# A change to a kernel

A Trainium2 kernel in raw Bass. Each change is traced through the code before it is run; then its result is given, and at the end why.

## The inputs

From the reference program:

~~~python
kernel_name = 'mk_gnn_resnorm_d2_gnn_r16_10d177'
~~~

The reference program's inputs, by name, type and shape:

~~~text
x: float32 [6250, 128]
src: int32 [206250]
dst: int32 [206250]
edge_type_4: int32 [206250]
edge_weight: float32 [206250]
L0_gnn_W1: float32 [4, 128, 128]
L0_gnn_b1: float32 [128]
L0_gnn_W2: float32 [4, 128, 128]
L0_gnn_b2: float32 [128]
L0_gnn_W3: float32 [4, 128, 128]
L0_gnn_b3: float32 [128]
L1_gnn_W: float32 [128, 128]
L1_gnn_att_src: float32 [2, 64]
L1_gnn_att_dst: float32 [2, 64]
L1_gnn_bias: float32 [128]
~~~

## The kernel

This version passes the check below. Parts that the changes do not touch are left out, as marked.

~~~python
from contextlib import ExitStack
import concourse.bass as bass
from concourse import mybir
F32, BF16 = mybir.dt.float32, mybir.dt.bfloat16
I32, U32, U16 = mybir.dt.int32, mybir.dt.uint32, mybir.dt.uint16
ALU = mybir.AluOpType
ACT = mybir.ActivationFunctionType
AX = mybir.AxisListType
P = 128
N_NODES, D, N_EDGES, N_TYPES, HEADS = 6250, 128, 206250, 4, 2
HC = D // HEADS
NB = -(-N_NODES // P)
# ... lines 13 to 18 left out
HIST = 26
BW = NB + 1
PARTS = 4
MARK = 1 << 13
GROUPS = [slice(g * 8, min((g + 1) * 8, SPAN)) for g in range(4)]
HALVES = [slice(0, 16), slice(16, SPAN)]
# ... lines 25 to 38 left out
ROW = HEADS * (HC + 1) + HEADS
GAT_W = ROW + HEADS
C = 7
CHUNKS = [slice(c * C, (c + 1) * C) for c in range(NB // C)]
# ... lines 43 to 57 left out
GP = 4
SLOT_SHIFT = (GP * D).bit_length() - 1
# ... lines 60 to 62 left out
ADDS = GRP.steps + 1
DONE_FROM = (3 * CSTEPS + CCOLS) // GP
BATCHES = [range(0, 1)] + [range(n + 1, n + 1 + GP) for n in range(0, NB - 1, GP)]
NBATCH = len(BATCHES)
# ... lines 67 to 73 left out
assert GP * (DONE_FROM + 1) == 3 * CSTEPS + CCOLS + 1 and DONE_FROM + NBATCH < GRP.steps and NB % GP == 1
# ... lines 75 to 81 left out
    def at(self, lag, times=1, plus=0):
        c = (self.base + lag) * times + plus
        return c if self.i is None else self.i * (self.plan.ring * times) + c
# ... lines 85 to 87 left out
def run_steps(eng, plan, behind, ahead, body, last=0):
# ... lines 89 to 97 left out
def wait_apart(eng, sem, value, count):
    eng.wait_ge(sem, value)
    eng.sem_inc(count, 1)
# ... lines 101 to 111 left out
def gnn_kernel(nc, x, src, dst, etype, weight, w1, b1, w2, b2, w3, b3, w_gat, att_src, att_dst,
               bias_gat, out):
    ctx = ExitStack()
    with ctx:
        def sb(name, shape, dt=F32, scope=ctx):
            return scope.enter_context(nc.sbuf_tensor(name, shape, dt))
# ... lines 118 to 120 left out
        counted = nc.dram_tensor("counted", [P, 1], F32).ap()
        by_dst = [nc.dram_tensor(f"by_dst_{n}", [EDGES_PAD + GAT.tiles * P, 1], dt).ap()
                  for n, dt in (("src", I32), ("dst", F32))]
        gcn_tables = [nc.dram_tensor(f"gcn_table{n}", [NB * P * N_TYPES, D], F32).ap() for n in range(2)]
        gat_table = nc.dram_tensor("gat_table", [NB * P + 1, ROW], F32).ap()
        iota = sb("iota", [P, P])
        iota_b = sb("iota_b", [P, P], BF16)
        ident = sb("ident", [P, P])
        ident_b = sb("ident_b", [P, P], BF16)
        before_b = sb("before_b", [P, P], BF16)
        ones_b = sb("ones_b", [P, P], BF16)
        before = sb("before", [P, P])
        ones = sb("ones", [P, P])
        zeros = sb("zeros", [P, NBINS], BF16)
        w_all = sb("w_all", [P, 3, N_TYPES * D])
        w_att = sb("w_att", [P, D])
        w_row = sb("w_row", [P, GAT_W])
        first_idx = sb("first_idx", [P, TURN], U32)
        first_sel = sb("first_sel", [RB, TURN])
        pad_row = sb("pad_row", [1, ROW])
        att_tmp = sb("att_tmp", [P, 2, D])
        bias = sb("bias", [P, 4, D])
        att = sb("att", [P, 2, D])
        inv_deg = sb("inv_deg", [P, NB])
        deg_mask = sb("deg_mask", [P, NB])
        falls_i = sb("falls_i", [1, 1], I32)
        gcn_at = sb("gcn_at", [33, ALL_GROUPS, GP + 1], I32)
        gat_block = sb("gat_block", [1, GAT.groups], I32)
        gat_at = sb("gat_at", [1, GAT.groups, 2], I32)
        gat_need = sb("gat_need", [1, GAT_GROUPS], I32)
        gat_base = sb("gat_base", [P, GAT.groups])
        xs = sb("xs", [P, NB, D])
        nodeT = sb("nodeT", [P, GP, P])
        node = nodeT[:, 2:GP, :]
        rows = sb("rows", [P, 4, N_TYPES * D])
        tile_col = sb("tile_col", [RB, CH * 4])
        iota_n = sb("iota_n", [P, CSTEPS])
        sort = ExitStack()
        src_i = sb("src_i", [P, COLS], I32, sort)
        w_f = sb("w_f", [P, COLS], F32, sort)
        dst_f = sb("dst_f", [P, COLS], F32, sort)
        src_hi = sb("src_hi", [P, COLS, 2], BF16, sort)
        dst_hi = sb("dst_hi", [P, COLS, 2], BF16, sort)
        vals = sb("vals", [P, PARTS, COLS], BF16, sort)
        step_no = sb("step_no", [RB, CH * 4], F32, sort)
        dst_next = sb("dst_next", [P, 1], I32, sort)
        pads = [sb(f"pads{n}", [P, GAT.tiles], dt, sort) for n, dt in (("src", I32), ("dst", F32))]
        falls = sb("falls", [P, 4], F32, sort)
# ... lines 169 to 218 left out
        others = sb("others", [P, 2, P], F32, tail)
        below = sb("below", [P, P], F32, tail)
        base = sb("base", [P, 2], F32, tail)
        at_stage = sb("at_stage", [P, SPAN], U32, tail)
        rec_stage = sb("rec_stage", [P, SPAN, PARTS], BF16, tail)
        pair_stage = [sb(f"pair_stage{n}", [P, SPAN], dt, tail)
                      for n, dt in (("src", I32), ("dst", F32))]
        tail.close()
        sort.close()
        loaded = ExitStack()
        sel = sb("sel", [RB, CH * 4, CCOLS], F32, loaded)
        loaded.close()
        acc_all = sb("acc", [P, NB + GP - 1, GAT_W])
        acc = acc_all[:, 0:NB, :]
        loaded = ExitStack()
        tiles = sb("tiles", [RB, CH * 4, P * PARTS], BF16, loaded)
        field = sb("field", [RB, 2, 3, 4 * P], F32, loaded)
        part_u = sb("part_u", [RB, 3, 4 * P], U16, loaded)
        loaded.close()
        z = sb("z", [P, NB, D])
        part_0 = sb("part_0", [RB, P], U16)
        stats = sb("stats", [P, NB, 6])
        mv = sb("mv", [P, NB, 2])
        src_plane = sb("src_plane", [P, GAT_GROUPS * GAT.tiles], I32)
        gcn_scope = ExitStack()
        rec_idx = sb("rec_idx", [P, CH * CCOLS], U32, gcn_scope)
        rec_lo = sb("rec_lo", [P, SLOT_TILES], F32, gcn_scope)
        rec_w = sb("rec_w", [P, SLOT_TILES], F32, gcn_scope)
        g_rows = sb("g_rows", [P, RING, D], F32, gcn_scope)
        listing = ExitStack()
        row_no = sb("row_no", [33, CSTEPS], F32, listing)
        row_i = sb("row_i", [33, CSTEPS], I32, listing)
        place_no = sb("place_no", [33, 2, CSTEPS], F32, listing)
        listing.close()
        g_hot = sb("g_hot", [P, 3, GP, P], F32, gcn_scope)
        gcn_scope.close()
        T, R = GAT.tiles, GAT.ring
        e_dst = sb("e_dst", [P, R, T])
        a_lo = sb("a_lo", [P, R, T])
        a_roll = sb("a_roll", [P, ROLL, T, ROW])
        a_rows = sb("a_rows", [P, R, T, ROW])
        a_miss = sb("a_miss", [P, 4, T, P], BF16)
        a_hot = sb("a_hot", [P, R, T, P])
        a_cand = sb("a_cand", [P, 2, HEADS, T, P])
        a_hotT = sb("a_hotT", [P, 2, T, P])
        a_msg = sb("a_msg", [P, 2, T, HEADS * (HC + 1)])
# ... lines 265 to 277 left out
        s_in = {n: sem(f"s_in_{n}") for n in ("src", "dst", "type", "weight", "x", "w", "bias", "next")}
# ... lines 279 to 297 left out
        s_land, s_ghot, s_gpe, s_gadd = (sem(n) for n in ("s_land", "s_ghot", "s_gpe", "s_gadd"))
        s_z = [sem(f"s_z{l}") for l in range(4)]
        s_tT = sem("s_tT")
        s_tc = sem("s_tc")
# ... lines 302 to 304 left out
        s_ln, s_ln2 = sem("s_ln"), sem("s_ln2")
# ... lines 306 to 326 left out
        acc_v = acc[:, :, 0:HEADS * (HC + 1)].rearrange("p b (h c) -> p b h c", h=HEADS)
        def sums_of(j):
            return bank[(2, 3, 5)[j % 3]]
        def spread(ap, shape):
            return ap.to_broadcast(shape)
        def product_bank(b):
            return bank[(1, 6, 7)[b % 3]][:, :]
        def turned(n):
            width = len(BATCHES[n])
            return nodeT[:, 0:width, :].rearrange("p b e -> p (b e)"), bank[4][:, 0:width * P]
        def turns(layer, n):
            return NB + (layer - 1) * NBATCH + n
# ... lines 339 to 346 left out
        def _(sp):
# ... lines 348 to 366 left out
            for l, b in enumerate((b1, b2, b3, bias_gat)):
                sp.dma_start(bias[:, l, :], b.partition_broadcast(P)).then_inc(s_in["bias"], 16)
            for l, a in enumerate((att_src, att_dst)):
                sp.dma_start(att[:, l, :], a.rearrange("h c -> (h c)").partition_broadcast(P)
                             ).then_inc(s_in["bias"], 16)
# ... lines 372 to 388 left out
            def write_table(layer, table):
                for b in range(NB):
                    k = b % 4
                    sp.wait_ge(s_tr, layer * NB + b + 1)
                    width = table.shape[1]
# ... lines 394 to 413 left out
            for c, cs in enumerate(CHUNKS):
                sp.wait_ge(s_one, c + 1)
                sp.dma_start(gat_table[0:NB * P, :].rearrange("(b p) w -> p b w", p=P)[:, cs, :], acc[:, cs, 0:ROW]
                             ).then_inc(s_gtw, 16)
            dst_groups = by_dst[1][0:EDGES_PAD, 0].rearrange("(g p t) -> p g t", p=P, t=T)
            def body(q):
                if q.live(2):
# ... lines 421 to 423 left out
                    sp.dma_start(e_dst[:, q.slot(2), :].unsqueeze(1), dst_groups[:, bass.ds(group, 1), :]
                                 ).then_inc(s_el[q.slot(2)], 16)
                if q.live(0):
# ... lines 427 to 431 left out
                    sp.dma_start(a_rows[:, q.slot(0), :, :].rearrange("p t k -> p (t k)").unsqueeze(1),
# ... lines 433 to 435 left out
            for c, cs in enumerate(CHUNKS):
                sp.wait_ge(s_fin, c + 1)
                if c == len(CHUNKS) - 1:
                    sp.wait_ge(s_last, 1)
                full = min(cs.stop, FULL)
                sp.dma_start(out[cs.start * P:full * P, :].rearrange("(b p) f -> p b f", p=P),
                             xs[:, cs.start:full, :]).then_inc(s_out, 16)
            sp.dma_start(out[FULL * P:, :], xs[0:REST, FULL, :]).then_inc(s_out, 16)
            sp.wait_ge(s_out, 16 * (len(CHUNKS) + 1))
        @block.gpsimd
        def _(pool):
# ... lines 447 to 478 left out
            def place_all(first_op, key, cols, starts_at):
# ... lines 480 to 493 left out
                with pool.Fori(0, BW) as i:
# ... lines 495 to 511 left out
                    done(nc.gpsimd.tensor_tensor(others[:, 1, :], others[:, 0, :], below[:, :], ALU.mult), i)
# ... lines 513 to 520 left out
                    done(nc.gpsimd.tensor_tensor(got[:, :], got[:, :], mine[:, 0:width], ALU.mult), i)
# ... lines 522 to 532 left out
            with pool.If(fell < 1):
                pool.sem_inc(s_paired, 1)
            with pool.Else():
# ... lines 536 to 546 left out
                for c in range(CH):
                    cols = slice(c * CCOLS, (c + 1) * CCOLS)
# ... lines 549 to 561 left out
                place_all(ops, dst_hi[:, :, 0], slice(0, COLS), None)
# ... lines 563 to 576 left out
                pool.sem_inc(s_paired, 1)
            def pass_landed(layer, n):
# ... lines 579 to 581 left out
                pool.sem_inc(s_land, tiles_n)
# ... lines 583 to 611 left out
            for c, cs in enumerate(CHUNKS):
                pool.wait_ge(s_tr, 3 * NB + (c + 1) * C)
                nc.gpsimd.memset(acc_v[:, cs, :, HC:], 1.0).then_inc(s_one, 1)
            pool.wait_ge(s_gtw, 16 * (len(CHUNKS) + 1))
# ... lines 616 to 632 left out
        def _(act):
# ... lines 634 to 636 left out
            nc.scalar.copy(dst_hi[:, :, :], spread(tmp_f[:, :].bitcast(I32).unsqueeze(2), two)).then_inc(s_wide, 1)
            act.wait_ge(s_key, 2)
            nc.scalar.copy(src_hi[:, :, :], spread(src_lo[:, :].unsqueeze(2), two)).then_inc(s_wide, 1)
            act.wait_ge(s_wide, 2)
            for c in range(CH):
                cols = slice(c * CCOLS, (c + 1) * CCOLS)
                for b in range(1, BW + 1):
# ... lines 644 to 646 left out
                    nc.scalar.activation(vals[:, n % 2, 0:CCOLS], src_hi[:, cols, 0], ACT.Relu,
                                         bias=iota[:, b:b + 1], scale=-1.0,
                                         accum_out=fewer[:, c, b + 1:b + 2]).then_inc(s_fewer, 1)
            act.wait_ge(s_sqrt, 1)
            nc.scalar.sqrt(inv_deg[:, :], inv_deg[:, :]).then_inc(s_sqrt, 1)
            act.wait_ge(s_z[0], 1)
            act.wait_ge(s_in["x"], 32)
            def span_body(q):
                if q.live(-1):
                    act.wait_ge(s_sums, q.at(-1, 2, 2))
                    nc.scalar.copy(packed[:, :], bank[4][:, 0:PARTS * BW]).then_inc(s_packed, 1)
                if of_block(q, -2):
# ... lines 659 to 662 left out
                    nc.scalar.activation(rows[:, q.slot(-2), :], bank[5][:, :], ACT.Copy,
                                         scale=inv_deg[:, bass.ds(b, 1)]).then_inc(s_tr, 1)
                if q.live(2):
# ... lines 666 to 668 left out
                    for g, cs in enumerate(GROUPS):
                        act.wait_ge(s_lower, q.at(2, len(GROUPS), g + 1))
                        n = cs.stop - cs.start
                        nc.scalar.copy(ranked[:, w, cs, :].rearrange("p c b -> p (c b)"),
                                       bank[g][:, 0:n * BW]).then_inc(s_ranked, 1)
                if q.live(1):
# ... lines 675 to 680 left out
                    nc.scalar.copy(val2[:, w, :, :, :],
                                   spread(vals[:, :, span].rearrange("p v c -> p c v").unsqueeze(3),
                                          [P, SPAN, PARTS, 2])).then_inc(s_val2, 1)
                if q.live(-1):
                    act.wait_ge(s_turned, q.at(-1, 1, 1))
                    if q.live(-5):
                        act.wait_ge(s_wrote, q.at(-5, 16, 16))
                    nc.scalar.copy(run[:, q.slot(-1), :].rearrange("p (e k) -> p k e", k=PARTS),
                                   bank[7][0:BW, :].rearrange("p (k e) -> p k e", k=PARTS)
                                   ).then_inc(s_run, 1)
                if of_block(q, -1):
                    act.wait_ge(s_tT, q.at(-1, 1, 1))
                    nc.scalar.copy(nodeT[:, q.slot(-1) % 2, :], bank[6][:, P:2 * P]).then_inc(s_tc, 1)
                if of_block(q, 0):
                    nc.scalar.copy(node[:, q.slot(0) % 2, :].unsqueeze(1), xs[:, bass.ds(q.at(0), 1), :]
                                   ).then_inc(s_node, 1)
            run_steps(act, SORT, 6, 3, span_body)
            for c in range(CH):
                steps = slice(c * CSTEPS, (c + 1) * CSTEPS)
                for n, plane in ((1, rec_lo), (2, rec_w)):
                    act.wait_ge(s_flip, 3 * c + n + 1)
# ... lines 702 to 711 stand in the diff
                    nc.scalar.copy(acc[:, b, :], product_bank(b)[:, 0:GAT_W]).then_inc(s_tr, 1)
            def end_layer(layer):
                def rows_of(n):
                    for b in BATCHES[n]:
                        act.wait_ge(s_tm, (layer + 1) * NB + b + 1)
                        act.wait_ge(s_tw[b % 4], 16 * (tw_before(layer + 1, b % 4) + b // 4))
                        nc.scalar.activation(rows[:, b % 4, :], product_bank(b), ACT.Copy,
                                             scale=inv_deg[:, b:b + 1]).then_inc(s_tr, 1)
# ... lines 720 to 731 stand in the diff
                                                        scale=mv[:, b, 1:2], bias=mv[:, b, 0:1])
                        last.then_inc(s_added, 1)
            for layer in range(3):
                end_layer(layer)
            def body(q):
                if q.live(2):
                    act.wait_ge(sa["max"], q.at(2, 1, 1))
                    nc.scalar.activation(a_hotT[:, q.slot(2) % 2, :, :], wide[:, q.slot(2) % 2, 0, :, :],
                                         ACT.Identity, bias=1.0, scale=1.0 / BIG).then_inc(sa["hotT"], 1)
                if q.live(4):
                    j, w = q.slot(4), q.slot(4) % 2
                    act.wait_ge(sa["miss"], q.at(4, 1, 1))
                    nc.scalar.activation(a_hot[:, j, :, :], a_miss[:, j % 4, :, :], ACT.Identity,
                                         bias=1.0, scale=-1.0)
                    if q.live(2):
                        act.wait_ge(sa["T"], q.at(2, 1, 1))
                    act.wait_ge(s_ag[j], q.landed(4))
                    for t in range(T):
                        for h in range(HEADS):
                            last = nc.scalar.activation(
                                a_cand[:, w, h, t, :], a_miss[:, j % 4, t, :], ACT.Identity, scale=-BIG,
                                bias=a_rows[:, j, t, ROW - HEADS + h:ROW - HEADS + h + 1])
                    last.then_inc(sa["cand"], 1)
                if q.live(2):
                    act.wait_ge(sa["m4"], q.at(2, 1, 1))
                    nc.scalar.activation(a_scale[:, q.slot(2), :], a_drop[:, q.slot(2), :], ACT.Exp
                                         ).then_inc(sa["scale"], 1)
                if q.live(0):
                    act.wait_ge(sa["e3"], q.at(0, 1, 1))
                    if q.live(-1):
                        act.wait_ge(sa["msg"], q.at(-1, 1, 1))
                    nc.scalar.activation(p_ps[:, q.slot(0), :, :], a_l[:, q.slot(0), :, :], ACT.Exp
                                         ).then_inc(sa["p"], 1)
            run_steps(act, GAT, 2, 5, body)
            act.wait_ge(s_den, 1)
            for c in DIVIDED:
                for b in range(c * C, (c + 1) * C):
                    for h in range(HEADS):
                        half = acc_v[:, b, h, 0:HC]
                        last = nc.scalar.activation(half, half, ACT.Copy, scale=z[:, b, h:h + 1])
# ... lines 772 to 778 stand in the diff
                        last = nc.scalar.activation(xs[:, b, :], xs[:, b, :], ACT.Identity,
                                                    scale=mv[:, b, 1:2], bias=mv[:, b, 0:1])
                    last.then_inc(s_fin, 1)
        @block.tensor
        def _(pe):
            pe.wait_ge(s_const, 2)
            pe.wait_ge(s_hot, 1)
            nc.tensor.matmul(bank[1][:, 256:256 + BW], lo_hot[:, 0, 0, :], zeros[:, 0:BW],
                             start=True, stop=False).then_inc(s_cnt, 1)
            with pe.Fori(0, COLS // (2 * HIST)) as i:
                for h in range(2):
                    pe.wait_ge(s_hot, i * 2 + h + 1)
                    for c in range(HIST):
                        last = nc.tensor.matmul(bank[1][:, 256:256 + BW], lo_hot[:, h, c, :],
                                                hi_hot[:, h, c, :], start=False, stop=False,
)
                    last.then_inc(s_cnt, 1)
            nc.tensor.matmul(bank[1][:, 256:256 + BW], lo_hot[:, 0, 0, :], zeros[:, 0:BW],
                             start=False, stop=True).then_inc(s_cnt, 1)
            pe.wait_ge(s_plan, 1)
# ... lines 799 to 842 left out
            def body(q):
                if q.live(3):
# ... lines 845 to 847 left out
                    if of_block(q, -2):
                        pe.wait_ge(s_tc, q.at(-2, 1, 1))
# ... lines 850 to 852 left out
                if q.live(2):
                    pe.wait_ge(s_first, q.at(2, 1, 1))
                    for g, cs in enumerate(GROUPS):
                        if q.live(1):
                            pe.wait_ge(s_ranked, q.at(1, len(GROUPS), g + 1))
                        n = cs.stop - cs.start
                        flat = bank[g][:, 0:n * BW]
                        nc.tensor.matmul(flat, before_b[:, :],
                                         hot[:, q.slot(2), cs, :].rearrange("p c b -> p (c b)"),
                                         start=True, stop=False)
                        for i, c in enumerate(range(cs.start, cs.stop)):
                            last = nc.tensor.matmul(bank[g][:, i * BW:(i + 1) * BW],
                                                    starts[:, q.slot(2) % 2, c:c + 1].to_broadcast([BW, P]),
                                                    ident_b[0:BW, 0:BW], start=False,
                                                    stop=(c == cs.stop - 1))
# ... lines 868 to 877 left out
                if q.live(0):
                    for h, cs in enumerate(HALVES):
                        pe.wait_ge(s_pv, q.at(0, 2, h + 1))
                        for n, c in enumerate(range(cs.start, cs.stop)):
# ... lines 882 to 885 left out
                if of_block(q, -1):
# ... lines 887 to 889 left out
                    nc.tensor.transpose(bank[6][:, P:2 * P], node[:, q.slot(-1) % 2, :], ident[:, :]
                                        ).then_inc(s_tT, 1)
                if of_block(q, -1):
                    pe.wait_ge(s_tc, q.at(-1, 1, 1))
# ... lines 894 to 936 left out
            def sum_gcn(layer):
                ahead = []
                def turn(n):
                    pe.wait_ge(s_z[layer + 1], BATCHES[n].stop)
                    if n:
                        pe.wait_ge(s_tc, turns(layer + 1, n - 1) + 1)
                    for i, b in enumerate(BATCHES[n]):
                        last = nc.tensor.transpose(bank[4][:, i * P:(i + 1) * P], z[:, b, :], ident[:, :])
                    last.then_inc(s_tT, 1)
                def products(n):
                    pe.wait_ge(s_tc, turns(layer + 1, n) + 1)
# ... lines 948 to 950 left out
                    for i, b in enumerate(BATCHES[n]):
                        if b >= 3:
                            pe.wait_ge(s_tr, (layer + 1) * NB + b - 2)
                        nc.tensor.matmul(product_bank(b)[:, 0:weights.shape[1]], nodeT[:, i, :], weights,
                                         start=True, stop=True).then_inc(s_tm, 1)
                def body(q):
# ... lines 957 to 959 left out
                    if n == NBATCH and layer < 2:
                        products(n - 1)
                    add_up(q, ahead.pop() if n >= 1 else places_of(q))
                    if 0 <= n < NBATCH:
# ... lines 964 to 971 left out
                def places_of(q):
                    _, values = nc.values_load_multi_w_load_instructions(
                        gcn_at[32:33, bass.ds(q.at(0), 1), :].rearrange("p g k -> p (g k)"),
                        engines=(mybir.EngineType.PE,), min_val=0, max_val=(RING - 1) * GP * D,
                        skip_runtime_bounds_check_because="a slot of the ring, and a block less its group's first")
                    return values
                def add_up(q, values):
                    j = q.slot(0)
                    tile = values[GP] & TILE_MASK
                    if q.live(-3) or layer:
                        pe.wait_ge(s_gadd, q.at(-3, 1, ADDS * layer + 2))
                    nc.tensor.matmul(sums_of(j)[:, :], zeros[0:1, 0:1].to_broadcast([1, P]),
                                     zeros[0:1, 0:1].to_broadcast([1, GP * D]), start=True, stop=False)
                    pe.wait_ge(s_ghot, q.at(0, 1, GRP.steps * layer + 1))
                    pe.wait_ge(s_land, tile + (CH * CCOLS * layer + 1))
                    for k in range(GP):
                        slot, place = values[k] >> SLOT_SHIFT, values[k] & (GP - 1) * D
                        last = nc.tensor.matmul(sums_of(j)[:, bass.ds(place, D)], g_hot[:, j % 3, k, :],
# ... lines 990 to 992 left out
                run_steps(pe, GRP, 3, 0, body, NBATCH + 1)
# ... lines 994 to 1014 left out
                        last = nc.tensor.matmul(pv_ps(j), a_hot[:, j, t, :],
                                                a_msg[:, j % 2, t, :], start=(t == 0), stop=(t == T - 1))
                    last.then_inc(sa["pv"], 1)
                if q.live(2):
                    j = q.slot(2)
                    pe.wait_ge(sa["pair"], q.at(2, 1, 1))
                    pe.wait_ge(sa["hotT"], q.at(2, 1, 1))
                    for t in range(T):
                        last = nc.tensor.matmul(node_ps(j)[:, t * 4:(t + 1) * 4], a_hotT[:, j % 2, t, :],
                                                a_pair[:, j, :], start=True, stop=True)
                    last.then_inc(sa["node"], 1)
            run_steps(pe, GAT, 2, 5, body)
        @block.vector
        def _(dve):
            V = nc.vector
            chain = Chain(dve, s_chain)
            V.memset(src_i[:, LAST_COLS:], PAD_NODE).then_inc(s_fill, 1)
            V.memset(dst_i[:, LAST_COLS:], PAD_NODE).then_inc(s_fill, 1)
            V.memset(type_i[:, LAST_COLS:], 0).then_inc(s_fill, 1)
            V.memset(w_f[:, LAST_COLS:], 0.0).then_inc(s_fill, 1)
            V.memset(xs[:, FULL, :], 0.0).then_inc(s_fill, 1)
# ... lines 1036 to 1041 stand in the diff
            def one_hot(out, key, table):
                rows_n, width = out.shape[1], out.shape[2]
                shape = [P, rows_n, width // 2, 2]
                return V.tensor_tensor(out.rearrange("p c (k j) -> p c k j", j=2),
                                       spread(table[:, 0:width].rearrange("p (k j) -> p k j", j=2).unsqueeze(1), shape),
                                       spread(key.unsqueeze(2), shape), ALU.is_equal)
            dve.wait_ge(s_const, 2)
            V.tensor_copy(ident_b[:, :], ident[:, :])
            V.tensor_copy(before_b[:, :], before[:, :])
            chain(V.tensor_copy(ones_b[:, :], ones[:, :]))
            two = [P, COLS, 2]
            dve.wait_ge(s_in["dst"], 48)
            low = dst_f[:, :].bitcast(I32)
            V.tensor_scalar(tmp_f[:, :].bitcast(I32), dst_i[:, :], 7, None, ALU.logical_shift_right
                            ).then_inc(s_key, 1)
            chain(V.tensor_scalar(low, dst_i[:, :], P - 1, None, ALU.bitwise_and))
            chain(V.tensor_copy(dst_lo[:, :, :], spread(low.unsqueeze(2), two)))
            dve.wait_ge(s_wide, 1)
            def hots(i, h):
                cs = bass.ds(i * (2 * HIST) + h * HIST, HIST)
                one_hot(lo_hot[:, h, :, :], dst_lo[:, cs, :], iota_b)
                one_hot(hi_hot[:, h, :, :], dst_hi[:, cs, :], iota_b).then_inc(s_hot, 1)
# ... lines 1064 to 1073 left out
            dve.sem_inc(s_plan, 1)
            chain(V.tensor_scalar(inv_deg[:, :], deg_f[:, :], 1.0, None, ALU.max))
            chain(V.tensor_scalar(deg_mask[:, :], deg_f[:, :], 0.0, None, ALU.is_gt))
            dve.wait_ge(s_fewer, CH * BW)
            dve.sem_inc(s_sqrt, 1)
            chain(V.memset(fewer[:, :, 0:2], 0.0))
            chain(V.scalar_tensor_tensor(src_count[:, :, :], fewer[:, :, 1:BW + 1], -2.0, fewer[:, :, 0:BW],
                                         ALU.mult, ALU.add))
            chain(V.tensor_tensor(src_count[:, :, :], src_count[:, :, :], fewer[:, :, 2:], ALU.add))
            dve.sem_inc(s_count, 1)
# ... lines 1084 to 1093 left out
            dve.sem_inc(s_plan, 1)
            dve.wait_ge(s_counted, 1)
            chain(V.tensor_copy(block_n[:, :], bank[6][0:BW, 0:CH]))
            dve.sem_inc(s_count, 1)
            dve.wait_ge(s_sqrt, 2)
            chain(V.reciprocal(inv_deg[:, :], inv_deg[:, :]))
            chain(V.tensor_tensor(inv_deg[:, :], inv_deg[:, :], deg_mask[:, :], ALU.mult))
            dve.sem_inc(s_z[0], 1)
            chain(V.tensor_copy(dst_f[:, :], dst_i[:, :]))
            dve.sem_inc(s_dst, 1)
# ... lines 1104 to 1110 left out
            dve.sem_inc(s_plan, 1)
# ... lines 1112 to 1115 left out
            chain(V.scalar_tensor_tensor(block_at[:, :], bin_at[:, :], float(P), bank[7][0:BW, 0:CH],
                                         ALU.mult, ALU.add))
# ... lines 1118 to 1125 left out
            def plan_groups():
                dve.wait_ge(s_planned, 3)
                chain(V.tensor_scalar(gat_base[:, :], bank[0][:, 0:GAT.groups], float(P), -float(P), ALU.mult, ALU.add))
# ... lines 1129 to 1137 left out
            def code_sources():
                chain(V.scalar_tensor_tensor(type_i[:, :], type_i[:, :], float(P), top, ALU.mult, ALU.add))
                chain(V.tensor_scalar(src_lo[:, :], src_i[:, :], P - 1, MARK, ALU.bitwise_and, ALU.bitwise_or))
                chain(V.tensor_tensor(codes[:, 2, :], type_i[:, :], src_lo[:, :], ALU.add))
                dve.sem_inc(s_vals, 1)
            V.memset(most[:, :], 0.0).then_inc(s_at, 1)
            def body(q):
                k3, w3, w1, w0 = q.slot(3), q.slot(3) % 2, q.slot(1) % 2, q.slot(0) % 2
                def weigh(h):
                    cs = HALVES[h]
                    n = cs.stop - cs.start
                    shape = [P, n, PARTS, BW // 2, 2]
                    return V.tensor_tensor(
                        v_hot[:, h, 0:n, :, :].rearrange("p c v (k j) -> p c v k j", j=2),
                        spread(hot[:, q.slot(0), cs, :].rearrange("p c (k j) -> p c k j", j=2).unsqueeze(2), shape),
                        spread(val2[:, w0, cs, :, :].unsqueeze(3), shape), ALU.mult).then_inc(s_pv, 1)
                def put(h):
                    cs = HALVES[h]
                    n = cs.stop - cs.start
                    if q.live(-1):
                        dve.wait_ge(s_sums, q.at(-1, 2, h + 1))
                    one_hot(p_hot[:, h, 0:n, :], pos[:, w0, cs, :], iota_b)
                if q.live(1):
                    dve.wait_ge(s_keys, q.at(1, 1, 1))
                    dve.wait_ge(s_ranked, q.at(1, len(GROUPS), len(GROUPS)))
                    V.tensor_tensor(picked[:, :, :], ranked[:, w1, :, :], hot[:, q.slot(1), :, :], ALU.mult
# ... lines 1164 to 1208 left out
                if q.live(1):
                    dve.wait_ge(s_pos, q.at(1, 3, 3))
                    V.tensor_copy(pos[:, w1, :, :], spread(pos_f[:, w1, :].unsqueeze(2), [P, SPAN, 2])
# ... lines 1212 to 1229 left out
            chain(V.tensor_tensor(start_diag[:, :, :], spread(ident[0:BW, 0:BW].unsqueeze(1), [BW, CH, BW]),
                                  spread(block_at[:, :].unsqueeze(2), [BW, CH, BW]), ALU.mult))
            dve.sem_inc(s_count, 1)
# ... lines 1233 to 1241 left out
            dve.sem_inc(s_tiled, 1)
# ... lines 1243 to 1245 left out
            dve.sem_inc(s_count, 1)
            dve.wait_ge(s_counted, 4)
            chain(V.tensor_copy(falls_i[:, :], bank[3][0:1, 0:1]))
            dve.sem_inc(s_list, 1)
# ... lines 1250 to 1253 left out
            dve.sem_inc(s_starts, 1)
# ... lines 1255 to 1260 left out
            chain(V.scalar_tensor_tensor(idx, idx, float(N_TYPES), part_0[:, :], ALU.mult, ALU.add))
            dve.sem_inc(s_field0, 1)
# ... lines 1263 to 1265 left out
            dve.wait_ge(s_in["bias"], 96)
# ... lines 1267 to 1270 left out
            chain(V.tensor_tensor(att_tmp[:, :, :], spread(w_att[:, :].unsqueeze(1), [P, 2, D]),
                                  att[:, :, :], ALU.mult))
# ... lines 1273 to 1275 left out
            dve.sem_inc(s_row, 1)
# ... lines 1277 to 1283 left out
            def decode(c):
                code = tiles[:, 4 * c:4 * c + 4, :].rearrange("p s (e k) -> p k (s e)", k=PARTS).bitcast(U16)
                idx, lo, w = (field[:, c % 2, n, :] for n in range(3))
                rest = slice(0 if c else P, 4 * P)
# ... lines 1288 to 1294 left out
                chain(V.scalar_tensor_tensor(idx[:, rest], idx[:, rest], float(N_TYPES), part_u[:, 0, rest],
                                             ALU.mult, ALU.add))
                dve.sem_inc(s_field, 1)
# ... lines 1298 to 1303 left out
                dve.sem_inc(s_field, 1)
# ... lines 1305 to 1316 left out
            def list_tiles(c):
# ... lines 1318 to 1322 left out
                chain(V.tensor_scalar(at, begun_blocks[32:33, c, :], float(D), None, ALU.mult))
                chain(V.tensor_tensor(by_group(off), by_group(at),
                                      spread(by_group(at)[:, :, 0:1], [1, CSTEPS // GP, GP]), ALU.subtract))
                dve.sem_inc(s_count, 1)
                chain(V.tensor_scalar(row, row, float(c * CCOLS + CCOLS - 1), None, ALU.min))
                chain(V.tensor_scalar(turn, row, 705.0, None, ALU.mult))
                V.tensor_copy(groups_of[:, c, :, GP], by_group(row)[:, :, GP - 1])
                chain(V.tensor_scalar(turn, turn, 16, None, ALU.logical_shift_right))
                chain(V.scalar_tensor_tensor(at, turn, -float(RING), row, ALU.mult, ALU.add))
                chain(V.scalar_tensor_tensor(groups_of[:, c, :, 0:GP], by_group(at), float(GP * D), by_group(off),
                                             ALU.mult, ALU.add))
# ... lines 1334 to 1337 left out
            chain(V.tensor_scalar(gat_block[:, :], gat_base[0:1, :], 1.0 / P, None, ALU.mult))
# ... lines 1339 to 1343 left out
            dve.sem_inc(s_count, 1)
# ... lines 1345 to 1350 left out
            def blocks_of(ap):
                _, values = nc.values_load_multi_w_load_instructions(
                    ap, engines=(mybir.EngineType.DVE,), min_val=0, max_val=NB - 1,
                    skip_runtime_bounds_check_because="a count of 1 to NB begun blocks, less one")
                return values
            def layer_gcn(layer):
                adds = ADDS * layer
                V.memset(acc_all[:, :, 0:D], 0.0).then_inc(s_gadd, 1)
                blocks = []
                def hot(q):
                    if q.live(2):
                        j = q.slot(2) % 3
                        if q.live(-1) or layer:
                            dve.wait_ge(s_gpe, q.at(-1, 1, GRP.steps * layer + 1))
                        for k in range(GP):
                            step = bass.ds(q.at(2, GP, k), 1)
                            last = V.tensor_scalar(g_hot[:, j, k, :], iota_ps, rec_lo[:, step], rec_w[:, step],
                                                   ALU.is_equal, ALU.mult)
                        last.then_inc(s_ghot, 1)
                def body(q):
                    n = q.base - DONE_FROM if q.i is None else -1
                    if layer < 2 or not 0 <= n < NBATCH:
                        hot(q)
                    if q.live(0):
                        j = q.slot(0)
                        if j % 3 == 0:
                            blocks[:] = blocks_of(gcn_at[0:1, bass.ds(q.at(0), 3), 0])
                        dve.wait_ge(s_gpe, q.at(0, 1, GRP.steps * layer + 1))
                        dst_ap = acc_all[:, bass.ds(blocks[j % 3], GP), 0:D]
# ... lines 1380 to 1424 stand in the diff
                chain(V.scalar_tensor_tensor(z[:, bs, :], xs[:, bs, :], 0.0, xs[:, bs, :],
                                             ALU.not_equal, ALU.mult))
                dve.sem_inc(s_z[3], len(BATCHES[n]))
            def third(n):
                bs = slice(BATCHES[n].start, BATCHES[n].stop)
                dve.wait_ge(s_ln2, n + 1)
                chain(V.reciprocal(mv[:, bs, 1], mv[:, bs, 1]))
                chain(V.scalar_tensor_tensor(mv[:, bs, 0], mv[:, bs, 0], -1.0, mv[:, bs, 1],
                                             ALU.mult, ALU.mult))
                dve.sem_inc(s_third, 1)
            for layer in range(3):
                layer_gcn(layer)
            chain(V.tensor_tensor(xs[:, :, :], xs[:, :, :], spread(bias[:, 3, :].unsqueeze(1), [P, NB, D]),
                                  ALU.add))
            dve.wait_ge(s_tr, 3 * NB + NB)
            V.tensor_copy(state[:, :, 0, :], acc[:, :, ROW - HEADS:ROW])
            chain(V.tensor_copy(state[:, :, 1, :], acc[:, :, ROW:]))
            first = z[:, :, 0:HEADS]
            chain(V.tensor_tensor(first, state[:, :, 0, :], state[:, :, 1, :], ALU.add))
            chain(V.scalar_tensor_tensor(state[:, :, 2, :], first, 0.2, first, ALU.mult, ALU.max))
            dve.sem_inc(sa["add"], 1)
            def body(q):
                m, e, h, j, k = q.slot(2), q.slot(0), q.slot(4), q.slot(-1), q.slot(-2)
                def miss(n):
                    ts = slice(2 * n, 2 * n + 2)
                    return V.tensor_tensor(a_miss[:, h % 4, ts, :], spread(iota_ps.unsqueeze(1), [P, 2, P]),
                                           spread(a_lo[:, h, ts].unsqueeze(2), [P, 2, P]), ALU.not_equal)
# ... lines 1452 to 1463 left out
                if q.live(2):
                    dve.wait_ge(sa["max"], q.at(2, 1, 1))
                    V.tensor_tensor(top_src, top_src, a_max[:, m, :].unsqueeze(1), ALU.max
# ... lines 1467 to 1472 left out
                if q.live(2):
                    dve.wait_ge(sa["m1"], q.at(2, 1, 1))
                    V.tensor_tensor(a_sum[:, m, :].unsqueeze(1), top_src, a_dst, ALU.add
                                    ).then_inc(sa["m2"], 1)
                if q.live(0):
                    dve.wait_ge(sa["e1"], q.at(0, 1, 1))
                    V.scalar_tensor_tensor(a_l[:, e, :, :], a_z[:, e, :, :], 0.2, a_z[:, e, :, :],
                                           ALU.mult, ALU.max).then_inc(sa["e2"], 1)
                if q.live(4):
                    miss(1).then_inc(sa["miss"], 1)
                if q.live(2):
                    dve.wait_ge(sa["m2"], q.at(2, 1, 1))
                    V.scalar_tensor_tensor(a_top[:, m, :], a_sum[:, m, :], 0.2, a_sum[:, m, :],
                                           ALU.mult, ALU.max).then_inc(sa["m3"], 1)
                if q.live(0):
                    dve.wait_ge(sa["e2"], q.at(0, 1, 1))
                    V.tensor_tensor(a_l[:, e, :, :], a_l[:, e, :, :], n[:, :, HEADS:], ALU.subtract
                                    ).then_inc(sa["e3"], 1)
                if q.live(2):
                    dve.wait_ge(sa["m3"], q.at(2, 1, 1))
                    V.tensor_tensor(a_drop[:, m, :].unsqueeze(1), top, a_top[:, m, :].unsqueeze(1),
                                    ALU.subtract).then_inc(sa["m4"], 1)
                if q.live(-1):
                    dve.wait_ge(sa["p"], q.at(-1, 1, 1))
                    V.scalar_tensor_tensor(
                        a_msg[:, j % 2, :, :].rearrange("p t (h c) -> p t h c", h=HEADS),
                        spread(p_ps[:, j, :, :].unsqueeze(3), [P, T, HEADS, HC + 1]), 1.0,
                        a_rows[:, j, :, 0:ROW - HEADS].rearrange("p t (h c) -> p t h c", h=HEADS),
                        ALU.min, ALU.mult).then_inc(sa["msg"], 1)
                if q.live(2):
                    dve.wait_ge(sa["m4"], q.at(2, 1, 1))
                    V.tensor_scalar(top, a_top[:, m, :].unsqueeze(1), 1.0, None, ALU.mult
                                    ).then_inc(sa["m5"], 1)
                if q.i is None and q.base == GAT.steps:
                    dve.wait_ge(sa["add"], q.at(-2, 1, 1))
# ... lines 1508 to 1514 stand in the diff
                    return V.scalar_tensor_tensor(part, part, a_scale[:, k, h:h + 1],
                                                  pv_ps(k)[:, hs].unsqueeze(1), ALU.mult, ALU.add)
                if q.live(-2):
                    dve.wait_ge(sa["scale"], q.at(-2, 1, 1))
                    dve.wait_ge(sa["pv"], q.at(-2, 1, 1))
                    if q.live(1):
                        dve.wait_ge(sa["node"], q.at(1, 1, 1))
                    dve.wait_ge(sa["add"], q.at(-2, 1, 1))
                    add(0)
                if q.live(2):
                    dve.wait_ge(sa["m5"], q.at(2, 1, 1))
                    V.tensor_scalar(a_pair[:, m, :].unsqueeze(1), dst_top, 1.0, None, ALU.mult
                                    ).then_inc(sa["pair"], 1)
                if q.live(-2):
                    add(1).then_inc(sa["add"], 1)
                if q.live(5):
                    l = q.slot(5)
                    dve.wait_ge(s_el[l], q.landed(5))
                    V.tensor_scalar(a_lo[:, l, :], e_dst[:, l, :],
                                    gat_base[:, bass.ds(q.at(5), 1)], None, ALU.subtract).then_inc(sa["lo"], 1)
            def quotients(bs):
                den = z[:, bs, 0:HEADS]
                chain(V.tensor_scalar(den, acc_v[:, bs, :, HC], 1e-16, None, ALU.add))
                chain(V.reciprocal(den, den))
            def divide(cs):
                for b in range(cs.start, cs.stop):
                    for h in range(HEADS):
                        half = xs[:, b, h * HC:(h + 1) * HC]
                        last = V.scalar_tensor_tensor(half, acc_v[:, b, h, 0:HC], z[:, b, h:h + 1], half,
                                                      ALU.mult, ALU.add)
                chain(last)
            run_steps(dve, GAT, 2, 5, body)
            dve.wait_ge(sa["add"], GAT.steps + 1)
            quotients(slice(NB - C, NB))
            for c in range(1, len(CHUNKS) + 1):
                if c < len(CHUNKS):
                    cs = CHUNKS[c]
                    if c in DIVIDED:
                        dve.wait_ge(s_divided, c - DIVIDED[0] + 1)
                        xs_v = xs[:, cs, :].rearrange("p b (h c) -> p b h c", h=HEADS)
# ... lines 1555 to 1561 stand in the diff
                chain(V.scalar_tensor_tensor(mv[:, cs, 0], mv[:, cs, 0], -1.0, mv[:, cs, 1],
                                             ALU.mult, ALU.mult))
                dve.sem_inc(s_den, 1)
            for b in range(NB - DVE_LAST, NB):
                last = V.tensor_scalar(xs[:, b, :], xs[:, b, :], mv[:, b, 1:2], mv[:, b, 0:1], ALU.mult, ALU.add)
            last.then_inc(s_last, 1)
_INS = ["x", "src", "dst", "edge_type_4", "edge_weight", "L0_gnn_W1", "L0_gnn_b1", "L0_gnn_W2",
        "L0_gnn_b2", "L0_gnn_W3", "L0_gnn_b3", "L1_gnn_W", "L1_gnn_att_src", "L1_gnn_att_dst",
        "L1_gnn_bias"]
def kernel(**inputs):
    import numpy as _np
    import concourse.bacc as _bacc
    from concourse import mybir as _mybir
    from concourse.bass_utils import run_bass_kernel_spmd as _run
    nc = _bacc.Bacc("TRN2", target_bir_lowering=False, num_devices=1)
    arrays, args = {}, []
    for name in _INS:
        a = _np.ascontiguousarray(inputs[name])
        arrays[f"in_{name}"] = a
        args.append(nc.dram_tensor(f"in_{name}", a.shape, _mybir.dt.from_np(a.dtype),
                                   kind="ExternalInput").ap())
    out = nc.dram_tensor("out_x", (N_NODES, D), F32, kind="ExternalOutput").ap()
# ... lines 1584 to 1586 left out
~~~

## The check

Each version is built for the chip and then run in the instruction-level simulator with its race detector on. The run must end, and the outputs must be finite and agree with the reference within bounds. A version can fail by a data race, a semaphore race, a deadlock, NaN or inf, wrong values, a read of memory that it has not written, or a refusal by the build. The simulator fills memory that was never written with NaN and refuses most reads of bytes that still belong to an earlier tile.

## Change 1, to the kernel above

~~~diff
--- before.py
+++ after.py
@@ -142,6 +142,7 @@
         bias = sb("bias", [P, 4, D])
         att = sb("att", [P, 2, D])
         inv_deg = sb("inv_deg", [P, NB])
+        eps = sb("eps", [P, 2])
         deg_mask = sb("deg_mask", [P, NB])
         falls_i = sb("falls_i", [1, 1], I32)
         gcn_at = sb("gcn_at", [33, ALL_GROUPS, GP + 1], I32)
@@ -702,10 +703,10 @@
                     nc.scalar.copy(plane[:, steps], plane_bank(c, n)[:, 0:CSTEPS]).then_inc(s_rec, 1)
             act.wait_ge(s_rec, 2 * CH)
             act.wait_ge(s_count, 9)
-            def ln_sqrt(n, blocks):
+            def ln_sqrt(n, blocks, constant):
                 cs = slice(blocks.start, blocks.stop)
                 act.wait_ge(s_ln, n + 1)
-                nc.scalar.sqrt(mv[:, cs, 1], mv[:, cs, 1]).then_inc(s_ln2, 1)
+                nc.scalar.activation(mv[:, cs, 1], mv[:, cs, 1], ACT.Sqrt, bias=constant).then_inc(s_ln2, 1)
             def gat_rows(n):
                 for b in BATCHES[n]:
                     act.wait_ge(s_tm, 3 * NB + b + 1)
@@ -720,12 +721,16 @@
                 for n in range(NBATCH + 1):
                     if n >= 1 and layer < 2:
                         rows_of(n - 1)
+                    if n < NBATCH and layer < 2:
+                        act.wait_ge(s_tT, turns(layer + 1, n) + 1)
+                        nc.scalar.copy(*turned(n)).then_inc(s_tc, 1)
+                    if n < NBATCH and layer == 2:
+                        ln_sqrt(n, BATCHES[n], eps[:, 0:1])
                     if n >= 1 and layer == 2:
                         act.wait_ge(s_tT, turns(3, n - 1) + 1)
                         nc.scalar.copy(*turned(n - 1)).then_inc(s_tc, 1)
                         gat_rows(n - 1)
                     if n < NBATCH and layer == 2:
-                        ln_sqrt(n, BATCHES[n])
                         act.wait_ge(s_third, n + 1)
                         for b in BATCHES[n]:
                             last = nc.scalar.activation(xs[:, b, :], xs[:, b, :], ACT.Identity,
@@ -772,7 +777,7 @@
                 last.then_inc(s_divided, 1)
             for c in range(len(CHUNKS) + 1):
                 if c < len(CHUNKS):
-                    ln_sqrt(NBATCH + c, CHUNKS[c])
+                    ln_sqrt(NBATCH + c, CHUNKS[c], eps[:, 1:2])
                 if c >= 1:
                     act.wait_ge(s_den, 1 + c)
                     for b in range((c - 1) * C, min(c * C, NB - DVE_LAST)):
@@ -1036,6 +1041,8 @@
             V.memset(pads[0][:, :], PAD_NODE)
             V.memset(pads[1][:, :], float(PAD_NODE)).then_inc(s_fill, 1)
             V.memset(dst_next[:, :], PAD_NODE).then_inc(s_fill, 1)
+            V.memset(eps[:, 0:1], 16.0 * 1e-5)
+            V.memset(eps[:, 1:2], 1e-5)
             V.memset(zeros[:, :], 0.0).then_inc(s_fill, 1)
             def pairs(ap, shape):
                 return spread(ap.unsqueeze(2), shape)
@@ -1380,45 +1387,40 @@
                         dve.wait_ge(s_gadd, q.at(0, 1, adds + 1))
                         V.tensor_tensor(dst_ap, dst_ap, sums_of(j).rearrange("p (k d) -> p k d", k=GP), ALU.add
                                         ).then_inc(s_gadd, 1)
+                        if 0 <= n < NBATCH:
+                            dve.wait_ge(s_gadd, q.at(0, 1, adds + 2))
+                            next_z(layer, slice(BATCHES[n].start, BATCHES[n].stop))
                         if layer == 2 and 1 <= n <= NBATCH:
                             masked(n - 1)
                         if 0 <= n < NBATCH:
-                            dve.wait_ge(s_gadd, q.at(0, 1, adds + 2))
-                            next_z(layer, slice(BATCHES[n].start, BATCHES[n].stop))
                             if layer < 2:
-                                dve.wait_ge(s_tT, turns(layer + 1, n) + 1)
-                                V.tensor_copy(*turned(n)).then_inc(s_tc, 1)
                                 if n == NBATCH - 1:
                                     chain(V.scalar_tensor_tensor(xs[:, :, :], xs[:, :, :], 1.0 if layer else 5.0,
                                                                  z[:, :, :], ALU.mult, ALU.add))
                             else:
-                                ln_stats(BATCHES[n], 16.0 * 1e-5)
+                                ln_stats(BATCHES[n])
                                 hot(q)
                                 third(n)
                 run_steps(dve, GRP, 3, 2, body, NBATCH + 1)
                 dve.wait_ge(s_gadd, adds + ADDS)
             def next_z(layer, bs):
-                shape = [P, bs.stop - bs.start, D]
-                chain(V.tensor_tensor(z[:, bs, :], acc[:, bs, 0:D],
-                                      spread(inv_deg[:, bs].unsqueeze(2), shape), ALU.mult))
-                chain(V.tensor_tensor(z[:, bs, :], z[:, bs, :],
-                                      spread(bias[:, layer, :].unsqueeze(1), shape), ALU.add))
+                for b in range(bs.start, bs.stop):
+                    last = V.scalar_tensor_tensor(z[:, b, :], acc[:, b, 0:D], inv_deg[:, b:b + 1],
+                                                  bias[:, layer, :], ALU.mult, ALU.add)
+                chain(last)
                 chain(V.scalar_tensor_tensor(z[:, bs, :], z[:, bs, :], 0.01, z[:, bs, :],
                                              ALU.mult, ALU.max))
                 if layer < 2:
-                    dve.sem_inc(s_z[layer + 1], shape[1])
+                    dve.sem_inc(s_z[layer + 1], bs.stop - bs.start)
                 else:
                     chain(V.tensor_tensor(xs[:, bs, :], xs[:, bs, :], z[:, bs, :], ALU.add))
-            def ln_stats(blocks, eps):
+            def ln_stats(blocks):
                 for b in blocks:
                     last = V.bn_stats(stats[:, b, :], xs[:, b, :])
                 chain(last)
                 for b in blocks:
                     last = V.bn_aggr(mv[:, b, :], stats[:, b, :])
-                chain(last)
-                var = mv[:, blocks.start:blocks.stop, 1]
-                chain(V.tensor_scalar(var, var, eps, None, ALU.add))
-                dve.sem_inc(s_ln, 1)
+                last.then_inc(s_ln, 1)
             def masked(n):
                 bs = slice(BATCHES[n].start, BATCHES[n].stop)
                 dve.wait_ge(s_added, n + 1)
@@ -1508,7 +1510,7 @@
                     quotients(slice(0, NB - C))
                     dve.sem_inc(s_den, 1)
                     divide(CHUNKS[0])
-                    ln_stats(range(C), 1e-5)
+                    ln_stats(range(C))
                 def add(h):
                     hs = slice(h * (HC + 1), (h + 1) * (HC + 1))
                     part = acc[:, bass.ds(b2, 1), hs]
@@ -1555,7 +1557,7 @@
                         chain(V.tensor_tensor(xs_v, xs_v, acc_v[:, cs, :, 0:HC], ALU.add))
                     else:
                         divide(cs)
-                    ln_stats(range(cs.start, cs.stop), 1e-5)
+                    ln_stats(range(cs.start, cs.stop))
                 cs = CHUNKS[c - 1]
                 dve.wait_ge(s_ln2, NBATCH + c)
                 chain(V.reciprocal(mv[:, cs, 1], mv[:, cs, 1]))
~~~

### Trace

**1. The hunks.**
- h1: new SBUF `eps` [P,2] F32.
- h2: `ln_sqrt` takes a bias and becomes `activation(Sqrt, bias=constant)`; touches `mv`, `s_ln`, `s_ln2`.
- h3: for layers 0 and 1 ACT now copies `turned(n)`, bank 4 to `nodeT`, with `s_tT`, `s_tc`. In layer 2 `ln_sqrt` moves before the turned copy and `gat_rows(n-1)`.
- h4: the tail passes `eps[:, 1:2]`.
- h5: DVE memsets both `eps` columns.
- h6: `next_z` precedes `masked(n-1)`; DVE loses its `s_tT` wait and copy; two whole-batch operations become one scalar_tensor_tensor per block; `ln_stats` loses the eps add and two chains, and `bn_aggr` carries the `s_ln` increment.
- h7, h8: callers drop the eps argument.

**2. Who writes eps before ACT reads it?** `V.memset(eps[:, 0:1], 16.0 * 1e-5)` and `V.memset(eps[:, 1:2], 1e-5)` cover all 128 rows of both columns. They carry no increment, but the following `V.memset(zeros...)` does, and the DVE queue is strict FIFO in the Trainium skill's PSUM page. ACT first reads `eps` after `act.wait_ge(s_ln, n + 1)`, whose increment sits on a `bn_aggr` issued far later, after many chained waits on DVE completions. The write is therefore complete. `eps` is in `ctx`, never closed, so nothing overlays it. `eps` itself holds 8 bytes per partition; the total cannot be formed.

**3. Is the biased Sqrt legal and equal?** ACTIVATE computes func(scale*in+bias), with bias as a [P,1] pointer, per the ScalarE page of the Trainium skill. Scale is not given; other calls without a scale, such as the `Exp` one, rely on the default of one. sqrt(var + 16e-5) in layer 2 and sqrt(var + 1e-5) in the tail are the old values. Input and output are the same `mv[:, cs, 1]` elements, as in the old sqrt. Closed.

**4. Does s_ln now rise too early?** The increment is on the last `bn_aggr`; earlier ones of the batch complete ahead of it in the FIFO. `bn_aggr` reads `stats` only after `chain(last)` over `bn_stats`. The next DVE access of that `mv` range is in `third(n)`, after `dve.wait_ge(s_ln2, n + 1)`, which ACT raises after its `s_ln` wait. In the tail, chunk c is aggregated, then chunk c-1 is touched after `s_ln2 >= NBATCH + c`. Counts: layer 2 gives NBATCH increments, then CHUNKS[0] gives NBATCH+1, matching `ln_sqrt(NBATCH + 0)`. Only DVE raises `s_ln`. Overwriting `mv` in the tail while ACT still reads layer 2's values is excluded by `masked`, which waits `s_added`.

**5. The new next_z.** For b, `acc[:, b, 0:D]`, `z[:, b, :]` and `bias[:, layer, :]` are each [128,128], and `inv_deg[:, b:b+1]` is [128,1]. All are SBUF F32 at partition 0. The result acc*inv_deg + bias is the former pair. `chain(last)` precedes the leaky maximum over the batch. Bias was waited by `dve.wait_ge(s_in["bias"], 96)`: four biases plus two att rows are 6*16 = 96. The acc add is waited by `s_gadd` at adds+2. Closed.

**6. Counts of s_tT and s_tc.** NB = 49; batches are 1 block, then twelve of 4, so NBATCH = 13. `turns(1,0)` = 49: ACT waits `s_tT >= 50`, which is 49 sort transposes plus one. `turns(1,12)` = 61, `turns(2,0)` = 62, `turns(2,12)` = 74, `turns(3,0)` = 75. ACT makes the `s_tc` increments in the same order: layer 0 at n = 0..12, layer 1 likewise, layer 2 for n-1 = 0..12. All visible increments of `s_tc` now come from ACT, so no two engines compete.

**7. Can the copy on ACT close a cycle?** Layer 0, n=0: DVE `next_z(0)` raises `s_z[1]` to 1; PE turns block 0; ACT copies. n=1: ACT runs `rows_of(0)` first, needing `s_tm` from `products(0)`, which needs `s_tc` for turn 0, already given. PE `turn(1)` needs the same value. Lines 964 to 971, holding the order of `turn(n)` and `products(n-1)`, are left out. With `turn(1)` first it needs, of ACT, only turn 0's copy; with `products(0)` first it needs the same copy. Neither order needs ACT's copy of turn 1. Middle, n=6: `rows_of(5)` drains four products as each `s_tm` arrives, while PE for b waits only for row b-3. Last, n=12: ACT does `rows_of(11)`, copies turn 12; PE at n=13 does `products(12)`; ACT at n=13 does `rows_of(12)`. No cycle.

**8. Can SP's table writes stop it?** `rows_of` waits `s_tw`, now in front of a copy. SP's write needs `s_tr` of that block. PE's product of b already waited for row b-3, so PE depended on those writes before the change too. SP's lines 377 to 388 are left out; the printed waits show no dependence on a later turn.

**9. WAR on nodeT and bank 4.** ACT overwrites `nodeT` with turn n after `rows_of(n-1)` has waited `s_tm` for every block of batch n-1, so the reads are complete whatever the hidden order. For layer 1, n=0, `rows_of(12)` of layer 0 precedes it. For layer 0, `node` aliases nodeT slots 2 and 3; `s_tT >= 50` is after the sort's transposes, and PE matmuls complete in program order. Its other readers there are PE instructions issued before `turn(0)`. Bank 4 is rewritten by PE only after `s_tc`; layer 1's `turn(0)` follows `products(12)`, which waited for the last copy. DVE's sums are in banks 2, 3, 5 and products in 1, 6, 7, so no new reader collides in bank 4.

**10. What did the removed DVE wait protect?** The wait on `s_tT` also told DVE that PE had read `z[bs]`. Could layer 1's `next_z` overwrite `z` under a layer 0 transpose? Before it, DVE passes `wait_ge(s_gpe, q.at(0, 1, GRP.steps * layer + 1))` with layer = 1. That increment comes from a PE group matmul issued after all layer 0 turns, and PE completes matmuls in order. The same holds from layer 1 to 2. The `xs` update at n=12 only reads `z` on DVE. After layer 2, `first = z[...]` follows `s_tr >= 4*NB`. Closed.

**11. Layer 2's reordering.** ACT at n waits `s_ln` n+1 before copying turn n-1. DVE reaches `ln_stats(n)` after `masked(n-1)`, which waits `s_added >= n`; ACT gave that at the end of iteration n-1. `masked(n-1)` raises `s_z[3]`, PE turns batch n-1, and ACT copies after the sqrt. DVE `third(n)` needs only the sqrt. At n=0 no turn is copied; at n=13 only turn and rows remain. `next_z(n)` writes z and xs of batch n while `masked(n-1)` touches batch n-1: disjoint. DVE then needs the next `s_gpe`; PE's `turn(n-1)` needs `s_z[3]` from `masked(n-1)` and the copy of n-2, and `products(n-1)` needs the copy of n-1, which ACT makes after `s_ln` n+1, raised by DVE before it waits for that `s_gpe`, so no loop closes.

**12. Weighing.** No fault was found. The riskiest new access is the rewriting of `z` in the next layer without DVE's `s_tT` wait; it is closed by `dve.wait_ge(s_gpe, ... GRP.steps * layer + 1)` and PE's in-order completion. The copy into `nodeT` is closed by `s_tm` in `rows_of`. The forecast is a pass, with the left-out PE and SP lines as the remaining doubt.

Verdict before the run: it passes the check (chance of passing: 88 in 100).

### Result

The version passed the check. It also gave the right result on a Trainium2 chip.

## Why change 1 passed

A near version read memory that it had not written, or went out of bounds:

~~~text
RuntimeError: Attempt to read data for sbuf tensor eps (id: 108) accessed memory that's potentially conflicting with
  - field (line 117, 
~~~

From that version to this one:

~~~diff
--- before.py
+++ after.py
@@ -143,4 +143,5 @@
         att = sb("att", [P, 2, D])
         inv_deg = sb("inv_deg", [P, NB])
+        eps = sb("eps", [P, 2])
         deg_mask = sb("deg_mask", [P, NB])
         falls_i = sb("falls_i", [1, 1], I32)
@@ -240,5 +241,4 @@
         stats = sb("stats", [P, NB, 6])
         mv = sb("mv", [P, NB, 2])
-        eps = sb("eps", [P, 2])
         src_plane = sb("src_plane", [P, GAT_GROUPS * GAT.tiles], I32)
         gcn_scope = ExitStack()
@@ -727,4 +727,9 @@
                     if n < NBATCH and layer == 2:
                         ln_sqrt(n, BATCHES[n], eps[:, 0:1])
+                    if n >= 1 and layer == 2:
+                        act.wait_ge(s_tT, turns(3, n - 1) + 1)
+                        nc.scalar.copy(*turned(n - 1)).then_inc(s_tc, 1)
+                        gat_rows(n - 1)
+                    if n < NBATCH and layer == 2:
                         act.wait_ge(s_third, n + 1)
                         for b in BATCHES[n]:
@@ -732,8 +737,4 @@
                                                         scale=mv[:, b, 1:2], bias=mv[:, b, 0:1])
                         last.then_inc(s_added, 1)
-                    if n >= 1 and layer == 2:
-                        act.wait_ge(s_tT, turns(3, n - 1) + 1)
-                        nc.scalar.copy(*turned(n - 1)).then_inc(s_tc, 1)
-                        gat_rows(n - 1)
             for layer in range(3):
                 end_layer(layer)
~~~

The easiest place to break was where `eps` gets its bytes. DVE fills it near the kernel's start (`V.memset(eps[:, 0:1], 16.0 * 1e-5)`), but ACT reads it as a bias only in layer 2 and in the tail. Its bytes must stay its own through the sort and decoding.

Here `sb("eps", [P, 2])` stands after `inv_deg`, ahead of every temporary scope, and in `ctx`. No scoped tensor can get its bytes while it lives.

The near version declared it after `mv`, also in `ctx`, but after the `loaded` scope holding `tiles`, `field` and `part_u` had been closed. The allocator could give it `field`'s freed bytes. The message fits: it reports that a read of `eps` touched memory potentially conflicting with `field`. `decode` writes `field` after the early memset, so the constants were likely overwritten before ACT's Sqrt read. The reading instruction is not named. The near version's other difference, the place of the turned copy and `gat_rows(n - 1)` in layer 2, does not bear on this message.

The rule comes from the code and the message: a tensor written early and read late must not be declared where it can get the freed bytes of a closed scope's tensor that is written in between.

For the rest, ACT's copy into `nodeT` is held by the `s_tm` waits in `rows_of`, and the rewriting of `z` by DVE's `s_gpe` wait.

The trace in hindsight. Step 2 met the deciding risk, but its reason is too weak. It says `eps` "is in `ctx`, never closed, so nothing overlays it"; the near version's `eps` was in `ctx` too and still conflicted with `field`. What protects it is its declaration before the temporary scopes.

Step 8 is false in "lines 377 to 388 are left out": the marker reads 372 to 388.

The other numbers recount correctly: 49 blocks, 13 batches, turns 49, 61, 62, 74 and 75, and 96 for the bias loads. Steps 7 and 8 rested partly on left-out PE and SP lines; the pass settles that no deadlock arises in the simulator, and the chip run also gave the right result.

To carry over. When a change adds a constant buffer written at the start and read late, check where it is declared relative to closed allocation scopes, and whether tensors of those scopes are written between its write and its read; being in the outer scope is not enough.
